# A change to a kernel

A Trainium2 kernel in raw Bass. Each change is traced through the code before it is run; then its result is given, and at the end why.

## The inputs

From the reference program:

~~~python
kernel_name = 'mk_vit_tower_d1_tok_img1024_r4_361add'
~~~

The reference program's inputs, by name, type and shape:

~~~text
x: float32 [16, 1, 1024, 256]
L0_tok_W1: float32 [256, 128]
L0_tok_b1: float32 [128]
L0_tok_W2: float32 [128, 1]
L0_tok_b2: float32 [1]
L0_attn_W_k: float32 [256, 256]
L0_attn_W_v: float32 [256, 256]
L0_attn_W_q: float32 [256, 256]
L0_ffn_W1: float32 [8, 1024, 256]
L0_ffn_b1: float32 [8, 1024]
L0_ffn_W2: float32 [8, 256, 1024]
L0_ffn_b2: float32 [8, 256]
~~~

## The kernel

This version passes the check below.

~~~python
import concourse.bass as bass
from concourse import mybir
from contextlib import ExitStack
STEPS, BATCH, DIM = 16, 1024, 256
HIDDEN = 128
BLOCKS, BLK = 32, 8
GROUPS, INTER = 8, 1024
LN_EPS, NORM_EPS = 1e-5, 1e-6
P = 128
KT = DIM // P
SLOTS = STEPS * BATCH // P
LANES = BATCH // P
PER_GROUP = SLOTS // GROUPS
QUAD = 4
PLANE = BLOCKS * BLK
STATE = BLK * PLANE
HALF = STATE // 2
OT = INTER // P
L_XT = 25
L_TOK = 23
L_XW = 14
L_SOFT = 15
L_LN1 = 11
L_KEY = 9
L_SUM = 6
L_SEED = 5
L_NORM = 4
L_INV = 3
L_RET = 2
L_DEL = 1
L_UPD = 0
L_QRY = -1
L_OUT = -2
L_LN2 = -6
L_FFN = -8
L_WC = 6
WC_PLAN = {0: ("product", 0, 0), 1: ("product", 0, 1), 2: ("transpose", 0, None),
           4: ("product", 1, 0), 5: ("product", 1, 1), 6: ("transpose", 1, None)}
FIRST_TURN, LAST_TURN = -L_XT, SLOTS - 1 - L_FFN
LOOP_FROM = 11
LOOP_TURNS = 16
LOOP_COUNT = (SLOTS - L_XT - LOOP_FROM) // LOOP_TURNS
LOOP_TO = LOOP_FROM + LOOP_COUNT * LOOP_TURNS
def vit_tower_kernel(nc, x_rows, x_cols, tok_w1, tok_b1, tok_w2, tok_b2, w_k, w_q, w_v,
                     ffn_w1, ffn_w2, ffn_b2, out):
    f32 = mybir.dt.float32
    i32 = mybir.dt.int32
    ALU = mybir.AluOpType
    ACT = mybir.ActivationFunctionType
    AX = mybir.AxisListType
    ctx = ExitStack()
    with ctx:
        def sb(name, shape, dt=f32):
            return ctx.enter_context(nc.sbuf_tensor(name, shape, dt))
        def pb(name, shape):
            return ctx.enter_context(nc.psum_tensor(name, shape, f32))
        def sem(name):
            return ctx.enter_context(nc.semaphore(name))
        state = sb("state", [P, LANES, STATE])
        ret_prod = sb("ret_prod", [P, STATE])
        out_prod = sb("out_prod", [P, STATE])
        xt_in = sb("xt_in", [P, 2, QUAD, KT, P])
        x_in = sb("x_in", [P, 2, QUAD, DIM])
        xw = sb("xw", [P, 16, DIM])
        xn = sb("xn", [P, 2, DIM])
        xnT = sb("xnT", [P, 16, KT, P])
        key = sb("key", [P, 8, DIM])
        key_sq = sb("key_sq", [P, 8, DIM])
        nkey = sb("nkey", [P, 4, DIM])
        deltaT = sb("deltaT", [P, 2, KT, P])
        silu = sb("silu", [P, 2, DIM])
        outT = sb("outT", [P, 2, KT, P])
        h2 = sb("h2", [P, 8, DIM])
        xn2 = sb("xn2", [P, 2, DIM])
        xn2T = sb("xn2T", [P, 2, KT, P])
        th = sb("th", [P, QUAD, P])
        w1g = sb("w1g", [P, OT, DIM + 1])
        w2g = sb("w2g", [P, OT, DIM])
        b2g = sb("b2g", [P, KT])
        wcT_half = sb("wcT_half", [P, DIM])
        wc_next = sb("wc_next", [P, KT, DIM])
        bc_next = sb("bc_next", [P, KT])
        wc = sb("wc", [P, KT, DIM])
        bc = sb("bc", [P, KT, P])
        wk_s = sb("wk_s", [P, KT, DIM])
        wq_s = sb("wq_s", [P, KT, DIM])
        wv_s = sb("wv_s", [P, KT, DIM])
        tw1 = sb("tw1", [P, KT, HIDDEN])
        tb1 = sb("tb1", [P, 1])
        tw2 = sb("tw2", [P, 1])
        tb2 = sb("tb2", [P, 1])
        ident = sb("ident", [P, P])
        eul = sb("eul", [P, QUAD])
        mone = sb("mone", [P, QUAD])
        mhalf = sb("mhalf", [P, QUAD])
        energy = sb("energy", [P, 2, QUAD])
        sm = sb("sm", [P, 3, QUAD])
        weight = sb("weight", [P, 2, QUAD])
        sum1 = sb("sum1", [P, 2])
        dev1 = sb("dev1", [P, DIM])
        raw2 = sb("raw2", [P, 2, 6])
        nmean1 = sb("nmean1", [P, 2, QUAD])
        dev_sq1 = sb("dev_sq1", [P, 2, QUAD])
        stat2 = sb("stat2", [P, 2, QUAD, 2])
        ve1 = sb("ve1", [P, QUAD])
        ve2 = sb("ve2", [P, QUAD])
        mr2 = sb("mr2", [P, QUAD])
        rstd1 = sb("rstd1", [P, 2, QUAD])
        rstd2 = sb("rstd2", [P, 2, QUAD])
        shift1 = sb("shift1", [P, 2, QUAD])
        shift2 = sb("shift2", [P, 2, QUAD])
        QB = QUAD * BLOCKS
        sumsq = sb("sumsq", [P, 2, QB])
        root = sb("root", [P, 3, QB])
        nt = sb("nt", [P, 4, QB])
        nnorm = sb("nnorm", [P, QB])
        nrecip = sb("nrecip", [P, 2, QB])
        warm = sb("warm", [P, 1])
        upd = pb("upd", [P, STATE])
        del_b = pb("del_b", [P, 512])
        qry_b = pb("qry_b", [P, 512])
        rec_b = pb("rec_b", [P, 512])
        frt_b = pb("frt_b", [P, 512])
        setup_in = sem("setup_in")
        ident_ok = sem("ident_ok")
        warm_ok = sem("warm_ok")
        xt_loaded = [sem("xt_loaded0"), sem("xt_loaded1")]
        x_loaded = [sem("x_loaded0"), sem("x_loaded1")]
        group_in = sem("group_in")
        stored = [sem(f"stored{i}") for i in range(4)]
        tok_ready = sem("tok_ready")
        th_ready = sem("th_ready")
        en_ready = sem("en_ready")
        e_ready = sem("e_ready")
        sm_step = sem("sm_step")
        xw_ready = sem("xw_ready")
        nmean1_ok = sem("nmean1_ok")
        stat1_ok = sem("stat1_ok")
        ln1_step = sem("ln1_step")
        xn_ready = sem("xn_ready")
        tr_ready = sem("tr_ready")
        xnT_ready = sem("xnT_ready")
        xn2T_ready = sem("xn2T_ready")
        key_b_ready = sem("key_b_ready")
        key_ready = sem("key_ready")
        ksq_ready = sem("ksq_ready")
        sumsq_ok = sem("sumsq_ok")
        seed_sh = sem("seed_sh")
        seed_ok = sem("seed_ok")
        newt = sem("newt")
        NEWT = 12
        nrec_ok = sem("nrec_ok")
        nkey_ok = sem("nkey_ok")
        ret_done = sem("ret_done")
        dT_ready = sem("dT_ready")
        dT_out = sem("dT_out")
        del_ready = sem("del_ready")
        outer_done = sem("outer_done")
        sum_done = sem("sum_done")
        state_new = sem("state_new")
        qry_ready = sem("qry_ready")
        outp_done = sem("outp_done")
        sqT_ready = sem("sqT_ready")
        silu_ready = sem("silu_ready")
        outT_ready = sem("outT_ready")
        ik_ready = sem("ik_ready")
        h2_ready = sem("h2_ready")
        raw2_ok = sem("raw2_ok")
        stat2_ok = sem("stat2_ok")
        ln2_step = sem("ln2_step")
        xn2_ready = sem("xn2_ready")
        y_ready = sem("y_ready")
        part_b_ready = sem("part_b_ready")
        part_ready = sem("part_ready")
        PARTS, PARTS_OUT = len(WC_PLAN), len(WC_PLAN) + KT
        wc_ready = sem("wc_ready")
        gp_past = sem("gp_past")
        dve_past = sem("dve_past")
        block = ctx.enter_context(nc.Block())
        SETUP_DMAS = 8
        class Turn:
            def __init__(self, it, n):
                self.it, self.n, self.static = it, n, isinstance(it, int)
            def has(self, lead):
                return not self.static or 0 <= self.n + lead < SLOTS
            def slot(self, lead):
                return self.n + lead
            def wait(self, eng, s, lead, per=1, part=None, start=0):
                c = per * (self.n + lead - start) + (per if part is None else part)
                if self.static:
                    c = min(c, per * (SLOTS - start))
                self._wait(eng, s, per * 16, c)
            def quad(self, lead):
                n = self.n + lead
                return n // QUAD if n % QUAD == 0 and self.has(lead) else None
            def wait_quad(self, eng, s, q, per, part):
                c = per * q + part
                self._wait(eng, s, per * 4, c)
            def _wait(self, eng, s, per_turn, c):
                assert self.static or c > 0
                if c > 0 or not self.static:
                    eng.wait_ge(s, per_turn * self.it + c)
        def first_step(t, lead):
            return t.static and t.slot(lead) < LANES
        def early(t):
            return t.static and t.n < -L_UPD
        def scorer_bank(t):
            return upd[:, 0:512] if early(t) else frt_b[:]
        def quads_over(n):
            return min(max((n + L_TOK) // QUAD, 0), SLOTS // QUAD)
        def parts_out(n):
            g, at = (n + L_WC) // PER_GROUP, (n + L_WC) % PER_GROUP
            done = sum(1 + (plan[2] == 1) for p, plan in WC_PLAN.items() if p <= at)
            return min(max(PARTS_OUT * g + done, 0), PARTS_OUT * GROUPS)
        def part_of(t):
            g, at = (t.n + L_WC) // PER_GROUP, (t.n + L_WC) % PER_GROUP
            if at not in WC_PLAN or (t.static and not 0 <= g < GROUPS):
                return g, 0, None
            return g, sum(p < at for p in WC_PLAN), WC_PLAN[at]
        def run(eng, turn):
            for n in range(FIRST_TURN, LOOP_FROM):
                turn(Turn(0, n))
            with eng.Fori(0, LOOP_COUNT) as it:
                for n in range(LOOP_FROM, LOOP_FROM + LOOP_TURNS):
                    turn(Turn(it, n))
            for n in range(LOOP_TO, LAST_TURN + 1):
                turn(Turn(0, n))
        def planes(ap):
            return ap.rearrange("p (j n i) -> p j n i", n=BLOCKS, i=BLK)
        @block.sync
        def _(sp):
            sp.dma_start(tw1[:], tok_w1).then_inc(setup_in, 16)
            sp.dma_start(tb1[:], tok_b1).then_inc(setup_in, 16)
            sp.dma_start(tw2[:], tok_w2).then_inc(setup_in, 16)
            sp.dma_start(tb2[:], tok_b2.broadcast_to([P, 1])).then_inc(setup_in, 16)
            def load_group(g):
                sp.dma_start(w1g[:], ffn_w1[g]).then_inc(group_in, 16)
                sp.dma_start(w2g[:], ffn_w2[g]).then_inc(group_in, 16)
                sp.dma_start(b2g[:], ffn_b2[g]).then_inc(group_in, 16)
            def turn(t):
                q = t.quad(L_XT)
                if q is not None:
                    t.wait(sp, tok_ready, L_XT - QUAD - 1)
                    sp.dma_start(xt_in[:, q % 2], x_cols[4 * t.it + q]).then_inc(xt_loaded[q % 2], 16)
                if t.n == FIRST_TURN:
                    sp.dma_start(wk_s[:], w_k).then_inc(setup_in, 16)
                    sp.dma_start(wq_s[:], w_q).then_inc(setup_in, 16)
                    sp.dma_start(wv_s[:], w_v).then_inc(setup_in, 16)
                    load_group(0)
                q = t.quad(L_XW + QUAD)
                if q is not None:
                    t.wait(sp, xw_ready, L_XW - 1)
                    sp.dma_start(x_in[:, q % 2], x_rows[4 * t.it + q]).then_inc(x_loaded[q % 2], 16)
                if t.n % PER_GROUP == 3 and 0 <= t.n // PER_GROUP < GROUPS - 1:
                    g = t.n // PER_GROUP + 1
                    sp.wait_ge(part_ready, PARTS_OUT * (t.it + g))
                    load_group(t.it + g)
                if t.has(L_FFN):
                    s = t.slot(L_FFN)
                    t.wait(sp, y_ready, L_FFN)
                    sp.dma_start(out[16 * t.it + s], h2[:, s % 8]).then_inc(stored[s % 4], 16)
            run(sp, turn)
            for i in range(4):
                sp.wait_ge(stored[i], 16 * SLOTS // 4)
        @block.gpsimd
        def _(gp):
            nc.gpsimd.memset(ident[:], 0.0).then_inc(ident_ok, 1)
            gp.wait_ge(ident_ok, 1)
            nc.gpsimd.affine_select(out=ident[:], in_=ident[:], compare_op=ALU.not_equal, fill=1.0, base=0,
                                    pattern=[[-1, P]], channel_multiplier=1).then_inc(ident_ok, 1)
            nc.gpsimd.memset(eul[:], 2.718281828459045).then_inc(ident_ok, 1)
            nc.gpsimd.memset(mone[:], -1.0).then_inc(ident_ok, 1)
            nc.gpsimd.memset(mhalf[:], -0.5).then_inc(ident_ok, 1)
            gp.wait_ge(ident_ok, 5)
            def layer_norm_1(t, q, lead):
                t.wait(gp, stat1_ok, lead + QUAD - 1)
                t.wait(gp, xn_ready, lead - QUAD - 1)
                gp.sem_inc(gp_past, 1)
                b = q % 2
                nc.gpsimd.tensor_scalar(ve1[:], dev_sq1[:, b], 1.0 / DIM, LN_EPS, ALU.mult,
                                        ALU.add).then_inc(ln1_step, 1)
                t.wait_quad(gp, ln1_step, q, 3, 1)
                nc.gpsimd.tensor_tensor(rstd1[:, b], ve1[:], mhalf[:], ALU.pow).then_inc(ln1_step, 1)
                t.wait_quad(gp, ln1_step, q, 3, 2)
                nc.gpsimd.tensor_tensor(shift1[:, b], nmean1[:, b], rstd1[:, b], ALU.mult).then_inc(ln1_step, 1)
            def layer_norm_2(t, q, lead):
                t.wait(gp, stat2_ok, lead + QUAD - 1)
                t.wait(gp, xn2_ready, lead - QUAD - 1)
                gp.sem_inc(gp_past, 1)
                b = q % 2
                nc.gpsimd.tensor_scalar(ve2[:], stat2[:, b, :, 1], 1.0, LN_EPS, ALU.mult,
                                        ALU.add).then_inc(ln2_step, 1)
                t.wait_quad(gp, ln2_step, q, 4, 1)
                nc.gpsimd.tensor_tensor(rstd2[:, b], ve2[:], mhalf[:], ALU.pow).then_inc(ln2_step, 1)
                t.wait_quad(gp, ln2_step, q, 4, 2)
                nc.gpsimd.tensor_tensor(mr2[:], stat2[:, b, :, 0], rstd2[:, b], ALU.mult).then_inc(ln2_step, 1)
                t.wait_quad(gp, ln2_step, q, 4, 3)
                gp.sem_inc(gp_past, 1)
                nc.gpsimd.tensor_scalar(shift2[:, b], mr2[:], -1.0, 0.0, ALU.mult, ALU.add).then_inc(ln2_step, 1)
            def square_sums(t, q):
                t.wait(gp, ksq_ready, L_SUM + QUAD - 1)
                sq = key_sq[:, (q % 2) * QUAD:(q % 2 + 1) * QUAD]
                for i, width in enumerate((DIM // 2, DIM // 4)):
                    nc.gpsimd.tensor_tensor(sq[:, :, 0:width], sq[:, :, 0:width], sq[:, :, width:2 * width],
                                            ALU.add).then_inc(sumsq_ok, 1)
                    t.wait_quad(gp, sumsq_ok, q, 3, i + 1)
                nc.gpsimd.tensor_tensor(sumsq[:, q % 2].rearrange("p (s n) -> p s n", n=BLOCKS), sq[:, :, 0:BLOCKS],
                                        sq[:, :, BLOCKS:2 * BLOCKS], ALU.add).then_inc(sumsq_ok, 1)
            def softmax(t, q):
                t.wait_quad(gp, e_ready, q, 1, 1)
                t.wait(gp, xw_ready, L_SOFT - QUAD - 1)
                b = q % 2
                nc.gpsimd.tensor_tensor(sm[:, 0], energy[:, b], energy[:, b], ALU.subtract).then_inc(sm_step, 1)
                t.wait_quad(gp, sm_step, q, 4, 1)
                nc.gpsimd.tensor_tensor(sm[:, 1], eul[:], sm[:, 0], ALU.pow).then_inc(sm_step, 1)
                t.wait_quad(gp, sm_step, q, 4, 2)
                nc.gpsimd.tensor_tensor(sm[:, 2], sm[:, 1], mone[:], ALU.pow).then_inc(sm_step, 1)
                t.wait_quad(gp, sm_step, q, 4, 3)
                nc.gpsimd.tensor_tensor(weight[:, b], sm[:, 1], sm[:, 2], ALU.mult).then_inc(sm_step, 1)
            def key_norm(t, q):
                b = q % 2
                s = sumsq[:, b]
                k = [0]
                tt, ts = nc.gpsimd.tensor_tensor, nc.gpsimd.tensor_scalar
                def step(op, dst, *args):
                    if op is ts:
                        gp.sem_inc(gp_past, 1)
                    op(dst, *args).then_inc(newt, 1)
                    k[0] += 1
                    if k[0] < NEWT:
                        t.wait_quad(gp, newt, q, NEWT, k[0])
                t.wait_quad(gp, seed_ok, q, 1, 1)
                step(tt, nt[:, 0], root[:, 0], root[:, 0], ALU.mult)
                step(tt, nt[:, 1], nt[:, 0], s, ALU.mult)
                step(ts, nt[:, 2], nt[:, 1], 0.375, -1.25, ALU.mult, ALU.add)
                step(tt, nt[:, 3], nt[:, 2], nt[:, 1], ALU.mult)
                step(ts, nt[:, 2], nt[:, 3], 1.0, 1.875, ALU.mult, ALU.add)
                step(tt, root[:, 1], root[:, 0], nt[:, 2], ALU.mult)
                step(tt, nt[:, 0], root[:, 1], root[:, 1], ALU.mult)
                step(tt, nt[:, 1], nt[:, 0], s, ALU.mult)
                step(ts, nt[:, 2], nt[:, 1], -0.5, 1.5, ALU.mult, ALU.add)
                step(tt, root[:, 2], root[:, 1], nt[:, 2], ALU.mult)
                step(tt, nt[:, 3], root[:, 2], s, ALU.mult)
                t.wait_quad(gp, nrec_ok, q - 1, 1, 1)
                step(ts, nnorm[:], nt[:, 3], -1.0, -NORM_EPS, ALU.mult, ALU.add)
                assert k[0] == NEWT
            def turn(t):
                if t.has(L_RET):
                    m = t.slot(L_RET)
                    q = m // QUAD
                    t.wait_quad(gp, nrec_ok, q, 1, 1)
                    t.wait(gp, key_ready, L_RET)
                    t.wait(gp, outer_done, L_RET - 4, per=2)
                    nc.gpsimd.tensor_tensor(
                        nkey[:, m % 4].rearrange("p (j n) -> p j n", n=BLOCKS),
                        key[:, m % 8].rearrange("p (j n) -> p j n", n=BLOCKS),
                        nrecip[:, q % 2, (m % QUAD) * BLOCKS:(m % QUAD + 1) * BLOCKS].unsqueeze(1)
                        .broadcast_to([P, BLK, BLOCKS]), ALU.mult).then_inc(nkey_ok, 1)
                if t.has(L_RET) and not first_step(t, L_RET):
                    t.wait(gp, nkey_ok, L_RET)
                    t.wait(gp, dT_ready, L_RET - 1)
                    for half in range(2):
                        t.wait(gp, state_new, L_RET - LANES, per=2, part=half + 1)
                        lo = half * HALF
                        nk = nkey[:, m % 4, half * P:(half + 1) * P]
                        nc.gpsimd.tensor_tensor(
                            ret_prod[:, lo:lo + HALF].rearrange("p (c i) -> p c i", i=BLK),
                            state[:, m % LANES, lo:lo + HALF].rearrange("p (c i) -> p c i", i=BLK),
                            nk.unsqueeze(2).broadcast_to([P, P, BLK]), ALU.mult).then_inc(ret_done, 1)
                q = t.quad(L_NORM)
                if q is not None:
                    key_norm(t, q)
                q = t.quad(L_SOFT)
                if q is not None:
                    softmax(t, q)
                q = t.quad(L_LN1)
                if q is not None:
                    layer_norm_1(t, q, L_LN1)
                q = t.quad(L_LN2)
                if q is not None:
                    layer_norm_2(t, q, L_LN2)
                q = t.quad(L_SUM)
                if q is not None:
                    square_sums(t, q)
            run(gp, turn)
        @block.tensor
        def _(pe):
            mm = nc.tensor.matmul
            def tr(dst, src, start=False, stop=False):
                return mm(dst, src, ident[:], start=start, stop=stop, is_transpose=True, skip_group_check=True)
            def plane_sums(prod, dst, done, t, lead, start, from_slot=0):
                for j in range(BLK):
                    if j % (BLK // 2) == 0:
                        t.wait(pe, done, lead, per=2, part=j // (BLK // 2) + 1, start=from_slot)
                    for h in range(KT):
                        col = j * PLANE + h * P
                        last = tr(dst[:, h * P:(h + 1) * P], prod[:, col:col + P],
                                  start=start and j == 0 and h == 0, stop=(j == BLK - 1))
                return last
            def scorer_read(t, back):
                t.wait(pe, th_ready, L_TOK - back)
                if not t.has(L_TOK - back):
                    pe.wait_ge(e_ready, quads_over(t.n - back))
                    pe.wait_ge(part_ready, parts_out(t.n - back))
            def turn(t):
                if t.has(L_OUT):
                    t.wait(pe, dT_out, L_DEL - 1)
                    plane_sums(out_prod, rec_b, outp_done, t, L_OUT, start=True).then_inc(sqT_ready, 1)
                if t.has(L_KEY) or t.has(L_FFN):
                    t.wait(pe, ksq_ready, L_KEY - 1)
                    if not t.has(L_KEY - 1):
                        t.wait(pe, xn2T_ready, L_FFN - 1)
                        scorer_read(t, 1)
                    if t.has(L_KEY):
                        s = t.slot(L_KEY)
                        t.wait(pe, xn_ready, L_KEY)
                        for k in range(KT):
                            last = tr(frt_b[:, k * P:(k + 1) * P], xn[:, s % 2, k * P:(k + 1) * P],
                                      start=(k == 0), stop=True)
                    if t.has(L_FFN):
                        s = t.slot(L_FFN)
                        t.wait(pe, xn2_ready, L_FFN)
                        for k in range(KT):
                            last = tr(frt_b[:, DIM + k * P:DIM + (k + 1) * P], xn2[:, s % 2, k * P:(k + 1) * P],
                                      start=(k == 0 and not t.has(L_KEY)), stop=True)
                    last.then_inc(tr_ready, 1)
                if t.has(L_QRY):
                    s = t.slot(L_QRY)
                    t.wait(pe, outp_done, L_QRY - 1, per=2)
                    for k in range(KT):
                        last = mm(qry_b[:, 0:DIM], xnT[:, s % 16, k, :], wq_s[:, k, :], start=(k == 0),
                                  stop=(k == KT - 1))
                    last.then_inc(qry_ready, 1)
                if t.has(L_OUT) or t.has(L_FFN):
                    t.wait(pe, outer_done, L_UPD, per=2)
                    if t.has(L_OUT):
                        s = t.slot(L_OUT)
                        t.wait(pe, outT_ready, L_OUT)
                        for h in range(KT):
                            last = tr(del_b[:, h * P:(h + 1) * P], outT[:, s % 2, h, :], start=(h == 0), stop=True)
                    if t.has(L_FFN):
                        s = t.slot(L_FFN)
                        if not t.has(L_DEL - 1):
                            t.wait(pe, h2_ready, L_OUT - 1)
                            t.wait(pe, y_ready, L_FFN - 1)
                        t.wait(pe, xn2T_ready, L_FFN)
                        if s % PER_GROUP == 0:
                            pe.wait_ge(wc_ready, 2 * (t.it + s // PER_GROUP + 1))
                        for k in range(KT):
                            mm(del_b[:, DIM:2 * DIM], xn2T[:, s % 2, k, :], wc[:, k, :],
                               start=(k == 0 and not t.has(L_OUT)), stop=False, skip_group_check=True)
                        for h in range(KT):
                            last = tr(del_b[:, DIM + h * P:DIM + (h + 1) * P], bc[:, h, :], stop=True)
                    last.then_inc(ik_ready, 1)
                g, part, plan = part_of(t)
                q = t.n + L_TOK - QUAD
                quad_over = q % QUAD == 0 and t.has(L_TOK - QUAD)
                opened = False
                if quad_over or t.has(L_TOK) or plan:
                    if t.n == -L_TOK:
                        pe.wait_ge(setup_in, 16 * 7)
                        pe.wait_ge(ident_ok, 2)
                    if early(t):
                        scorer_read(t, 1)
                    else:
                        t.wait(pe, xnT_ready, L_KEY)
                        t.wait(pe, xn2T_ready, L_FFN)
                bank = scorer_bank(t)
                if plan:
                    kind, h, c = plan
                    if part == 0:
                        pe.wait_ge(group_in, 48 * (t.it + g + 1))
                    if kind == "product":
                        for o in range(OT):
                            last = mm(bank[:, DIM:DIM + P + c], w2g[:, o, h * P:(h + 1) * P],
                                      w1g[:, o, c * P:(c + 1) * P + c], start=(o == 0), stop=(o == OT - 1),
                                      skip_group_check=True)
                    else:
                        pe.wait_ge(part_ready, PARTS_OUT * (t.it + g) + (h + 1) * PARTS_OUT // KT - 1)
                        for k in range(KT):
                            last = tr(bank[:, DIM + k * P:DIM + (k + 1) * P], wcT_half[:, k * P:(k + 1) * P],
                                      start=(k == 0), stop=True)
                    opened = True
                    last.then_inc(part_b_ready, 1)
                if quad_over:
                    for i in range(QUAD):
                        last = mm(bank[:, P + i:P + i + 1], th[:, i, :], tw2[:],
                                  start=(i == 0 and not opened), stop=True, skip_group_check=True)
                    opened = True
                    last.then_inc(en_ready, 1)
                if t.has(L_TOK):
                    s = t.slot(L_TOK)
                    if s % QUAD == 0:
                        pe.wait_ge(xt_loaded[s // QUAD % 2], 32 * t.it + 16 * (s // QUAD // 2 + 1))
                    for k in range(KT):
                        last = mm(bank[:, 0:P], tw1[:, k, :], xt_in[:, s // QUAD % 2, s % QUAD, k, :],
                                  start=(k == 0 and not opened), stop=(k == KT - 1), skip_group_check=True)
                    last.then_inc(tok_ready, 1)
                if t.has(L_DEL):
                    s = t.slot(L_DEL)
                    t.wait(pe, outT_ready, L_OUT)
                    for h in range(KT):
                        for k in range(KT):
                            last = mm(rec_b[:, h * P:(h + 1) * P], wv_s[:, k, h * P:(h + 1) * P], xnT[:, s % 16, k, :],
                               start=(h == 0 and k == 0), stop=(first_step(t, L_DEL) and k == KT - 1),
                               skip_group_check=True)
                    if not first_step(t, L_DEL):
                        last = plane_sums(ret_prod, rec_b, ret_done, t, L_DEL, start=False, from_slot=LANES)
                    last.then_inc(dT_ready, 1)
                if t.has(L_KEY):
                    s = t.slot(L_KEY)
                    t.wait(pe, xnT_ready, L_KEY)
                    t.wait(pe, xn2T_ready, L_FFN)
                    if not early(t):
                        scorer_read(t, 0)
                    for k in range(KT):
                        last = mm(frt_b[:, 0:DIM], xnT[:, s % 16, k, :], wk_s[:, k, :], start=(k == 0),
                                  stop=(k == KT - 1))
                    last.then_inc(key_b_ready, 1)
                if t.has(L_DEL):
                    s = t.slot(L_DEL)
                    t.wait(pe, dT_out, L_DEL)
                    t.wait(pe, outer_done, L_DEL - 1, per=2)
                    t.wait(pe, h2_ready, L_OUT)
                    t.wait(pe, y_ready, L_FFN)
                    for h in range(KT):
                        last = tr(del_b[:, h * P:(h + 1) * P], deltaT[:, s % 2, h, :], start=(h == 0), stop=True)
                    last.then_inc(del_ready, 1)
            run(pe, turn)
        @block.scalar
        def _(act):
            fn = nc.scalar.activation
            act.wait_ge(ident_ok, 2)
            fn(warm[:], ident[:, 0:1], ACT.Silu).then_inc(warm_ok, 1)
            def scorer(t):
                g, part, plan = part_of(t)
                q = t.n + L_TOK - QUAD
                quad_over = q % QUAD == 0 and t.has(L_TOK - QUAD)
                if plan or quad_over or t.has(L_TOK):
                    if t.n == -L_TOK:
                        act.wait_ge(setup_in, 16 * 7)
                    if plan:
                        act.wait_ge(part_b_ready, PARTS * (t.it + g) + part + 1)
                    if quad_over:
                        act.wait_ge(en_ready, 4 * t.it + q // QUAD + 1)
                    t.wait(act, tok_ready, L_TOK)
                bank = scorer_bank(t)
                if plan:
                    kind, h, c = plan
                    if part == 0 and (not t.static or g > 0):
                        act.wait_ge(wc_ready, 2 * (t.it + g))
                    if kind == "product":
                        fn(wcT_half[:, c * P:(c + 1) * P], bank[:, DIM:DIM + P], ACT.Copy).then_inc(part_ready, 1)
                        if c == 1:
                            fn(bc_next[:, h:h + 1], bank[:, DIM + P:DIM + P + 1], ACT.Identity,
                               bias=b2g[:, h:h + 1]).then_inc(part_ready, 1)
                    else:
                        fn(wc_next[:, :, h * P:(h + 1) * P],
                           bank[:, DIM:2 * DIM].rearrange("p (k c) -> p k c", k=KT), ACT.Copy).then_inc(part_ready, 1)
                if quad_over:
                    t.wait_quad(act, sm_step, q // QUAD - 2, 4, 4)
                    fn(energy[:, q // QUAD % 2], bank[:, P:P + QUAD], ACT.Identity, bias=tb2[:]).then_inc(e_ready, 1)
                if t.has(L_TOK):
                    s = t.slot(L_TOK)
                    fn(th[:, s % QUAD], bank[:, 0:P], ACT.Tanh, bias=tb1[:]).then_inc(th_ready, 1)
            def turn(t):
                if t.has(L_KEY):
                    s = t.slot(L_KEY)
                    qp = s // QUAD % 2
                    t.wait_quad(act, ln1_step, s // QUAD, 3, 3)
                    fn(xn[:, s % 2], xw[:, s % 16], ACT.Identity, scale=rstd1[:, qp, s % QUAD:s % QUAD + 1],
                       bias=shift1[:, qp, s % QUAD:s % QUAD + 1]).then_inc(xn_ready, 1)
                if t.has(L_FFN):
                    s = t.slot(L_FFN)
                    qp = s // QUAD % 2
                    t.wait_quad(act, ln2_step, s // QUAD, 4, 4)
                    fn(xn2[:, s % 2], h2[:, s % 8], ACT.Identity, scale=rstd2[:, qp, s % QUAD:s % QUAD + 1],
                       bias=shift2[:, qp, s % QUAD:s % QUAD + 1]).then_inc(xn2_ready, 1)
                if t.has(L_FFN) and t.slot(L_FFN) % PER_GROUP == 0:
                    g = t.slot(L_FFN) // PER_GROUP
                    act.wait_ge(part_ready, PARTS_OUT * (t.it + g + 1))
                    t.wait(act, y_ready, L_FFN - 1)
                    fn(wc[:], wc_next[:], ACT.Copy).then_inc(wc_ready, 1)
                    fn(bc[:], bc_next[:].unsqueeze(2).broadcast_to([P, KT, P]), ACT.Copy).then_inc(wc_ready, 1)
                if t.has(L_OUT):
                    s = t.slot(L_OUT)
                    t.wait(act, sqT_ready, L_OUT)
                    fn(silu[:, s % 2], rec_b[:, 0:DIM], ACT.Silu).then_inc(silu_ready, 1)
                if t.has(L_KEY) or t.has(L_FFN):
                    act.wait_ge(tr_ready, 16 * t.it + t.n + L_KEY + 1)
                    if t.has(L_FFN):
                        s = t.slot(L_FFN)
                        fn(xn2T[:, s % 2].rearrange("p k b -> p (k b)"), frt_b[:, DIM:2 * DIM],
                           ACT.Copy).then_inc(xn2T_ready, 1)
                    if t.has(L_KEY):
                        s = t.slot(L_KEY)
                        t.wait(act, qry_ready, L_KEY - 16)
                        fn(xnT[:, s % 16].rearrange("p k b -> p (k b)"), frt_b[:, 0:DIM],
                           ACT.Copy).then_inc(xnT_ready, 1)
                for half in range(2):
                    if half == 1:
                        scorer(t)
                    if t.has(L_UPD):
                        s = t.slot(L_UPD)
                        lo = half * HALF
                        if first_step(t, L_UPD):
                            t.wait(act, outer_done, L_UPD, per=2, part=half + 1)
                            fn(state[:, s % LANES, lo:lo + HALF], upd[:, lo:lo + HALF], ACT.Tanh,
                               scale=-1.0).then_inc(state_new, 1)
                        else:
                            t.wait(act, sum_done, L_UPD, per=2, part=half + 1, start=LANES)
                            fn(state[:, s % LANES, lo:lo + HALF], upd[:, lo:lo + HALF],
                               ACT.Tanh).then_inc(state_new, 1)
                if t.has(L_XW):
                    s = t.slot(L_XW)
                    qp, i = s // QUAD % 2, s % QUAD
                    if i == 0:
                        act.wait_ge(x_loaded[qp], 32 * t.it + 16 * (s // QUAD // 2 + 1))
                        t.wait_quad(act, sm_step, s // QUAD, 4, 4)
                        t.wait_quad(act, ln1_step, s // QUAD - 2, 3, 3)
                    t.wait(act, h2_ready, L_XW - 16)
                    fn(xw[:, s % 16], x_in[:, qp, i], ACT.Copy, scale=weight[:, qp, i:i + 1],
                       accum_out=sum1[:, s % 2:s % 2 + 1]).then_inc(xw_ready, 1)
                    t.wait(act, xw_ready, L_XW)
                    fn(nmean1[:, qp, i:i + 1], sum1[:, s % 2:s % 2 + 1], ACT.Copy,
                       scale=-1.0 / DIM).then_inc(nmean1_ok, 1)
                if t.has(L_DEL):
                    s = t.slot(L_DEL)
                    t.wait(act, dT_ready, L_DEL)
                    fn(deltaT[:, s % 2].rearrange("p h b -> p (h b)"), rec_b[:, 0:DIM], ACT.Copy).then_inc(dT_out, 1)
                if t.has(L_XW):
                    s = t.slot(L_XW)
                    qp, i = s // QUAD % 2, s % QUAD
                    t.wait(act, nmean1_ok, L_XW)
                    t.wait(act, stat1_ok, L_XW - 1)
                    fn(dev1[:], xw[:, s % 16], ACT.Square, bias=nmean1[:, qp, i:i + 1],
                       accum_out=dev_sq1[:, qp, i:i + 1]).then_inc(stat1_ok, 1)
                if t.has(L_KEY):
                    s = t.slot(L_KEY)
                    t.wait(act, key_b_ready, L_KEY)
                    t.wait(act, nkey_ok, L_KEY - 8)
                    fn(key[:, s % 8], frt_b[:, 0:DIM], ACT.Copy).then_inc(key_ready, 1)
                    if s % QUAD == 0:
                        t.wait_quad(act, sumsq_ok, s // QUAD - 2, 3, 3)
                    fn(key_sq[:, s % 8], frt_b[:, 0:DIM], ACT.Square).then_inc(ksq_ready, 1)
            run(act, turn)
        @block.vector
        def _(dve):
            tt = nc.vector.tensor_tensor
            def turn(t):
                if t.has(L_UPD):
                    s = t.slot(L_UPD)
                    t.wait(dve, nkey_ok, L_UPD)
                    t.wait(dve, del_ready, L_UPD)
                    nk = nkey[:, s % 4].rearrange("p (j n) -> p j n", n=BLOCKS)
                    delta = del_b[:, 0:DIM].rearrange("p (n i) -> p n i", i=BLK)
                    JH = BLK // 2
                    for half in range(2):
                        t.wait(dve, state_new, L_UPD - 1, per=2, part=half + 1)
                        tt(planes(upd[:, half * HALF:(half + 1) * HALF]),
                           delta.unsqueeze(1).broadcast_to([P, JH, BLOCKS, BLK]),
                           nk[:, half * JH:(half + 1) * JH].unsqueeze(3).broadcast_to([P, JH, BLOCKS, BLK]),
                           ALU.mult).then_inc(outer_done, 1)
                if t.has(L_OUT):
                    s = t.slot(L_OUT)
                    t.wait(dve, silu_ready, L_OUT)
                    tt(outT[:, s % 2].rearrange("p h b -> p (h b)"), rec_b[:, 0:DIM], silu[:, s % 2],
                       ALU.mult).then_inc(outT_ready, 1)
                if t.has(L_UPD):
                    s = t.slot(L_UPD)
                    for half in range(0 if first_step(t, L_UPD) else 2):
                        lo = half * HALF
                        t.wait(dve, outer_done, L_UPD, per=2, part=half + 1)
                        tt(upd[:, lo:lo + HALF], state[:, s % LANES, lo:lo + HALF], upd[:, lo:lo + HALF],
                           ALU.subtract).then_inc(sum_done, 1)
                if t.has(L_OUT) or t.has(L_FFN):
                    dve.wait_ge(ik_ready, 16 * t.it + t.n + L_OUT + 1)
                if t.has(L_OUT):
                    s = t.slot(L_OUT)
                    t.wait_quad(dve, stored[s % 4], (s - 8) // 4, 16, 16)
                    tt(h2[:, s % 8], del_b[:, 0:DIM], xw[:, s % 16], ALU.add).then_inc(h2_ready, 1)
                if t.has(L_FFN):
                    s = t.slot(L_FFN)
                    tt(h2[:, s % 8], del_b[:, DIM:2 * DIM], h2[:, s % 8], ALU.add).then_inc(y_ready, 1)
                if t.has(L_OUT):
                    s = t.slot(L_OUT)
                    t.wait(dve, h2_ready, L_OUT)
                    nc.vector.bn_stats(raw2[:, s % 2], h2[:, s % 8]).then_inc(raw2_ok, 1)
                if t.has(L_QRY):
                    s = t.slot(L_QRY)
                    t.wait(dve, qry_ready, L_QRY)
                    t.wait(dve, sqT_ready, L_QRY - 1)
                    for half in range(2):
                        lo = half * HALF
                        t.wait(dve, state_new, L_QRY, per=2, part=half + 1)
                        tt(out_prod[:, lo:lo + HALF].rearrange("p (c i) -> p c i", i=BLK),
                           state[:, s % LANES, lo:lo + HALF].rearrange("p (c i) -> p c i", i=BLK),
                           qry_b[:, half * P:(half + 1) * P].unsqueeze(2).broadcast_to([P, P, BLK]),
                           ALU.mult).then_inc(outp_done, 1)
                if t.has(L_OUT):
                    s = t.slot(L_OUT)
                    t.wait(dve, raw2_ok, L_OUT)
                    if s % QUAD == 0:
                        t.wait_quad(dve, ln2_step, s // QUAD - 2, 4, 4)
                    dve.sem_inc(dve_past, 1)
                    nc.vector.bn_aggr(stat2[:, s // QUAD % 2, s % QUAD], raw2[:, s % 2]).then_inc(stat2_ok, 1)
                q = t.quad(L_INV)
                if q is not None:
                    t.wait_quad(dve, newt, q, NEWT, NEWT)
                    t.wait(dve, nkey_ok, L_INV - QUAD - 1)
                    nc.vector.reciprocal(nrecip[:, q % 2], nnorm[:]).then_inc(nrec_ok, 1)
                q = t.quad(L_SEED)
                if q is not None:
                    t.wait_quad(dve, sumsq_ok, q, 3, 3)
                    t.wait_quad(dve, newt, q - 1, NEWT, NEWT)
                    nc.vector.tensor_scalar(nt[:, 3].bitcast(i32), sumsq[:, q % 2].bitcast(i32), 1, None,
                                            ALU.logical_shift_right).then_inc(seed_sh, 1)
                    t.wait_quad(dve, seed_sh, q, 1, 1)
                    nc.vector.tensor_scalar(root[:, 0].bitcast(i32), nt[:, 3].bitcast(i32), -1.0, float(0x5f3759df),
                                            ALU.mult, ALU.add).then_inc(seed_ok, 1)
            run(dve, turn)
def kernel(x, L0_tok_W1, L0_tok_b1, L0_tok_W2, L0_tok_b2, L0_attn_W_k, L0_attn_W_v, L0_attn_W_q,
           L0_ffn_W1, L0_ffn_b1, L0_ffn_W2, L0_ffn_b2):
    import numpy as np
    import concourse.bacc as bacc
    from concourse import mybir
    from concourse.bass_utils import run_bass_kernel_spmd
    rows = np.asarray(x).reshape(SLOTS, P, DIM)
    x_rows = rows.reshape(SLOTS // QUAD, QUAD, P, DIM).transpose(0, 2, 1, 3)
    x_cols = rows.reshape(SLOTS // QUAD, QUAD, P, KT, P).transpose(0, 4, 1, 3, 2)
    def jn(w):
        return np.asarray(w).reshape(BLOCKS, BLK, KT, P).transpose(3, 2, 1, 0).reshape(P, KT, DIM)
    arrays = {
        "x_rows": x_rows,
        "x_cols": x_cols,
        "tok_w1": np.asarray(L0_tok_W1).reshape(KT, P, HIDDEN).transpose(1, 0, 2),
        "tok_b1": np.asarray(L0_tok_b1).reshape(P, 1),
        "tok_w2": np.asarray(L0_tok_W2),
        "tok_b2": np.asarray(L0_tok_b2).reshape(1, 1),
        "w_k": jn(L0_attn_W_k),
        "w_q": jn(L0_attn_W_q),
        "w_v": np.asarray(L0_attn_W_v).reshape(DIM, KT, P).transpose(2, 1, 0),
        "ffn_w1": np.concatenate([np.asarray(L0_ffn_W1).reshape(GROUPS, P, OT, DIM),
                                  np.asarray(L0_ffn_b1).reshape(GROUPS, P, OT, 1)], axis=3),
        "ffn_w2": np.asarray(L0_ffn_W2).transpose(0, 2, 1).reshape(GROUPS, P, OT, DIM),
        "ffn_b2": np.asarray(L0_ffn_b2).reshape(GROUPS, KT, P).transpose(0, 2, 1),
    }
    arrays = {name: np.ascontiguousarray(a) for name, a in arrays.items()}
    nc = bacc.Bacc("TRN2", target_bir_lowering=False, num_devices=1)
    args = [nc.dram_tensor(name, a.shape, mybir.dt.float32, kind="ExternalInput").ap() for name, a in arrays.items()]
    out = nc.dram_tensor("out", (SLOTS, P, DIM), mybir.dt.float32, kind="ExternalOutput").ap()
    by_name = dict(zip(arrays, args))
    vit_tower_kernel(nc, out=out, **by_name)
    r = run_bass_kernel_spmd(nc, [arrays], core_ids=[0])
    return r.results[0]["out"].reshape(STEPS, BATCH, DIM)
~~~

## The check

Each version is built for the chip and then run in the instruction-level simulator with its race detector on. The run must end, and the outputs must be finite and agree with the reference within bounds. A version can fail by a data race, a semaphore race, a deadlock, NaN or inf, wrong values, a read of memory that it has not written, or a refusal by the build. The simulator fills memory that was never written with NaN and refuses most reads of bytes that still belong to an earlier tile.

## Change 1, to the kernel above

~~~diff
--- before.py
+++ after.py
@@ -205,7 +205,9 @@
         def early(t):
             return t.static and t.n < -L_UPD
         def scorer_bank(t):
-            return upd[:, 0:512] if early(t) else frt_b[:]
+            return upd[:, t.n % 2 * 512:(t.n % 2 + 1) * 512] if early(t) else frt_b[:]
+        def key_bank(t):
+            return qry_b if early(t) else frt_b
         def quads_over(n):
             return min(max((n + L_TOK) // QUAD, 0), SLOTS // QUAD)
         def parts_out(n):
@@ -350,7 +352,7 @@
                     q = m // QUAD
                     t.wait_quad(gp, nrec_ok, q, 1, 1)
                     t.wait(gp, key_ready, L_RET)
-                    t.wait(gp, outer_done, L_RET - 4, per=2)
+                    t.wait(gp, outer_done, L_RET - 4)
                     nc.gpsimd.tensor_tensor(
                         nkey[:, m % 4].rearrange("p (j n) -> p j n", n=BLOCKS),
                         key[:, m % 8].rearrange("p (j n) -> p j n", n=BLOCKS),
@@ -407,7 +409,10 @@
                     t.wait(pe, dT_out, L_DEL - 1)
                     plane_sums(out_prod, rec_b, outp_done, t, L_OUT, start=True).then_inc(sqT_ready, 1)
                 if t.has(L_KEY) or t.has(L_FFN):
-                    t.wait(pe, ksq_ready, L_KEY - 1)
+                    if early(t):
+                        t.wait(pe, xnT_ready, L_KEY - 1)
+                    else:
+                        t.wait(pe, ksq_ready, L_KEY - 1)
                     if not t.has(L_KEY - 1):
                         t.wait(pe, xn2T_ready, L_FFN - 1)
                         scorer_read(t, 1)
@@ -432,7 +437,7 @@
                                   stop=(k == KT - 1))
                     last.then_inc(qry_ready, 1)
                 if t.has(L_OUT) or t.has(L_FFN):
-                    t.wait(pe, outer_done, L_UPD, per=2)
+                    t.wait(pe, outer_done, L_UPD)
                     if t.has(L_OUT):
                         s = t.slot(L_OUT)
                         t.wait(pe, outT_ready, L_OUT)
@@ -461,7 +466,7 @@
                         pe.wait_ge(setup_in, 16 * 7)
                         pe.wait_ge(ident_ok, 2)
                     if early(t):
-                        scorer_read(t, 1)
+                        scorer_read(t, 2)
                     else:
                         t.wait(pe, xnT_ready, L_KEY)
                         t.wait(pe, xn2T_ready, L_FFN)
@@ -511,16 +516,18 @@
                     s = t.slot(L_KEY)
                     t.wait(pe, xnT_ready, L_KEY)
                     t.wait(pe, xn2T_ready, L_FFN)
-                    if not early(t):
+                    if early(t):
+                        t.wait(pe, ksq_ready, L_KEY - 1)
+                    else:
                         scorer_read(t, 0)
                     for k in range(KT):
-                        last = mm(frt_b[:, 0:DIM], xnT[:, s % 16, k, :], wk_s[:, k, :], start=(k == 0),
+                        last = mm(key_bank(t)[:, 0:DIM], xnT[:, s % 16, k, :], wk_s[:, k, :], start=(k == 0),
                                   stop=(k == KT - 1))
                     last.then_inc(key_b_ready, 1)
                 if t.has(L_DEL):
                     s = t.slot(L_DEL)
                     t.wait(pe, dT_out, L_DEL)
-                    t.wait(pe, outer_done, L_DEL - 1, per=2)
+                    t.wait(pe, outer_done, L_DEL - 1)
                     t.wait(pe, h2_ready, L_OUT)
                     t.wait(pe, y_ready, L_FFN)
                     for h in range(KT):
@@ -532,6 +539,19 @@
             fn = nc.scalar.activation
             act.wait_ge(ident_ok, 2)
             fn(warm[:], ident[:, 0:1], ACT.Silu).then_inc(warm_ok, 1)
+            def normalise(t):
+                if t.has(L_KEY):
+                    s = t.slot(L_KEY)
+                    qp = s // QUAD % 2
+                    t.wait_quad(act, ln1_step, s // QUAD, 3, 3)
+                    fn(xn[:, s % 2], xw[:, s % 16], ACT.Identity, scale=rstd1[:, qp, s % QUAD:s % QUAD + 1],
+                       bias=shift1[:, qp, s % QUAD:s % QUAD + 1]).then_inc(xn_ready, 1)
+                if t.has(L_FFN):
+                    s = t.slot(L_FFN)
+                    qp = s // QUAD % 2
+                    t.wait_quad(act, ln2_step, s // QUAD, 4, 4)
+                    fn(xn2[:, s % 2], h2[:, s % 8], ACT.Identity, scale=rstd2[:, qp, s % QUAD:s % QUAD + 1],
+                       bias=shift2[:, qp, s % QUAD:s % QUAD + 1]).then_inc(xn2_ready, 1)
             def scorer(t):
                 g, part, plan = part_of(t)
                 q = t.n + L_TOK - QUAD
@@ -564,18 +584,8 @@
                     s = t.slot(L_TOK)
                     fn(th[:, s % QUAD], bank[:, 0:P], ACT.Tanh, bias=tb1[:]).then_inc(th_ready, 1)
             def turn(t):
-                if t.has(L_KEY):
-                    s = t.slot(L_KEY)
-                    qp = s // QUAD % 2
-                    t.wait_quad(act, ln1_step, s // QUAD, 3, 3)
-                    fn(xn[:, s % 2], xw[:, s % 16], ACT.Identity, scale=rstd1[:, qp, s % QUAD:s % QUAD + 1],
-                       bias=shift1[:, qp, s % QUAD:s % QUAD + 1]).then_inc(xn_ready, 1)
-                if t.has(L_FFN):
-                    s = t.slot(L_FFN)
-                    qp = s // QUAD % 2
-                    t.wait_quad(act, ln2_step, s // QUAD, 4, 4)
-                    fn(xn2[:, s % 2], h2[:, s % 8], ACT.Identity, scale=rstd2[:, qp, s % QUAD:s % QUAD + 1],
-                       bias=shift2[:, qp, s % QUAD:s % QUAD + 1]).then_inc(xn2_ready, 1)
+                if not early(t):
+                    normalise(t)
                 if t.has(L_FFN) and t.slot(L_FFN) % PER_GROUP == 0:
                     g = t.slot(L_FFN) // PER_GROUP
                     act.wait_ge(part_ready, PARTS_OUT * (t.it + g + 1))
@@ -604,7 +614,7 @@
                         s = t.slot(L_UPD)
                         lo = half * HALF
                         if first_step(t, L_UPD):
-                            t.wait(act, outer_done, L_UPD, per=2, part=half + 1)
+                            t.wait(act, outer_done, L_UPD)
                             fn(state[:, s % LANES, lo:lo + HALF], upd[:, lo:lo + HALF], ACT.Tanh,
                                scale=-1.0).then_inc(state_new, 1)
                         else:
@@ -635,14 +645,17 @@
                     t.wait(act, stat1_ok, L_XW - 1)
                     fn(dev1[:], xw[:, s % 16], ACT.Square, bias=nmean1[:, qp, i:i + 1],
                        accum_out=dev_sq1[:, qp, i:i + 1]).then_inc(stat1_ok, 1)
+                if t.static and early(Turn(0, t.n + 1)):
+                    normalise(Turn(0, t.n + 1))
                 if t.has(L_KEY):
                     s = t.slot(L_KEY)
                     t.wait(act, key_b_ready, L_KEY)
                     t.wait(act, nkey_ok, L_KEY - 8)
-                    fn(key[:, s % 8], frt_b[:, 0:DIM], ACT.Copy).then_inc(key_ready, 1)
+                    bank = key_bank(t)
+                    fn(key[:, s % 8], bank[:, 0:DIM], ACT.Copy).then_inc(key_ready, 1)
                     if s % QUAD == 0:
                         t.wait_quad(act, sumsq_ok, s // QUAD - 2, 3, 3)
-                    fn(key_sq[:, s % 8], frt_b[:, 0:DIM], ACT.Square).then_inc(ksq_ready, 1)
+                    fn(key_sq[:, s % 8], bank[:, 0:DIM], ACT.Square).then_inc(ksq_ready, 1)
             run(act, turn)
         @block.vector
         def _(dve):
@@ -654,13 +667,9 @@
                     t.wait(dve, del_ready, L_UPD)
                     nk = nkey[:, s % 4].rearrange("p (j n) -> p j n", n=BLOCKS)
                     delta = del_b[:, 0:DIM].rearrange("p (n i) -> p n i", i=BLK)
-                    JH = BLK // 2
-                    for half in range(2):
-                        t.wait(dve, state_new, L_UPD - 1, per=2, part=half + 1)
-                        tt(planes(upd[:, half * HALF:(half + 1) * HALF]),
-                           delta.unsqueeze(1).broadcast_to([P, JH, BLOCKS, BLK]),
-                           nk[:, half * JH:(half + 1) * JH].unsqueeze(3).broadcast_to([P, JH, BLOCKS, BLK]),
-                           ALU.mult).then_inc(outer_done, 1)
+                    t.wait(dve, state_new, L_UPD - 1, per=2)
+                    tt(planes(upd[:]), delta.unsqueeze(1).broadcast_to([P, BLK, BLOCKS, BLK]),
+                       nk.unsqueeze(3).broadcast_to([P, BLK, BLOCKS, BLK]), ALU.mult).then_inc(outer_done, 1)
                 if t.has(L_OUT):
                     s = t.slot(L_OUT)
                     t.wait(dve, silu_ready, L_OUT)
@@ -670,7 +679,7 @@
                     s = t.slot(L_UPD)
                     for half in range(0 if first_step(t, L_UPD) else 2):
                         lo = half * HALF
-                        t.wait(dve, outer_done, L_UPD, per=2, part=half + 1)
+                        t.wait(dve, outer_done, L_UPD)
                         tt(upd[:, lo:lo + HALF], state[:, s % LANES, lo:lo + HALF], upd[:, lo:lo + HALF],
                            ALU.subtract).then_inc(sum_done, 1)
                 if t.has(L_OUT) or t.has(L_FFN):
~~~

### Trace

**Step 1. The hunks in order.**
1. `scorer_bank` now alternates early turns between `upd[:, 0:512]` and `upd[:, 512:1024]`. New `key_bank` gives `qry_b` early and `frt_b` later.
2. The `nkey` write waits on `outer_done` with a count of 1 per slot.
3. The early transpose wait changes from `ksq_ready` to `xnT_ready`.
4. The shared `del_b` wait on `outer_done` becomes 1 per slot.
5. The early scorer wait on PE goes from `scorer_read(t, 1)` to `scorer_read(t, 2)`.
6. The key matmul uses `key_bank`, with an early `ksq_ready` wait.
7. The `del_b` delta transpose waits 1 per slot.
8. `normalise` is split out of the ACT turn and, for early turns, runs at the end of the turn before.
9. The first-step tanh waits 1 per slot.
10. ACT reads the key from `key_bank`.
11. DVE does the outer product in one instruction with one `outer_done` increment.
12. The subtraction waits 1 per slot.

**Step 2. The `outer_done` recount (hunks 2, 4, 7, 9, 11, 12).** There is one increment per slot: `ALU.mult).then_inc(outer_done, 1)`. The waiters are GpSimd `L_RET - 4`, PE `L_UPD`, PE `L_DEL - 1`, ACT first step, and DVE subtraction; all five now use `per=1`. In the loop `_wait` uses `per * 16` per trip, and 16 slots pass per trip, so the counts agree. The product waits for `state_new` with `per=2` and the default part 2, so both halves of the previous slot's tanh are done before all four banks are overwritten. In the first steps, ACT half 0 and half 1 both wait for the same whole product. Does DVE turn n then wait on anything later than itself? It needs `state_new` of slot n-1, from ACT turn n-1, which needs `sum_done` of slot n-1, already issued on DVE. No cycle is seen here.

**Step 3. The operands of the one-piece product.** `planes(upd[:])` is [P, 8, 32, 8], and both inputs are broadcast to the same shape. One input is in PSUM (`del_b`) and one in SBUF (`nkey`), which the Trainium skill's PSUM page allows, as at most one tensor input comes from PSUM. The output is fp32 over four banks written by DVE, and the one-bank limit concerns a matmul. Legal.

**Step 4. Early key in `qry_b` (hunks 3, 6, 10).** At n = -9 the key of slot 0 goes to `qry_b[:, 0:256]`. At n = -8 PE waits `ksq_ready` for slot 0 before writing slot 1, so ACT's two reads are over. The last early write is n = -1, slot 8. The first query matmul is n = 1, slot 0; PE at n = 0 and n = 1 takes the non-early branch `t.wait(pe, ksq_ready, L_KEY - 1)`, which at n = 0 covers slot 8. Then `qry_b` is free. `frt_b` in early turns holds only transposes, and `xnT_ready` for slot n+8 is the read of the previous one. Both readings close.

**Step 5. The moved `normalise` (hunk 8).** For turn m it runs at the end of ACT turn m-1 when m < 0, and turn 0 still runs it at its own start, so each slot is done once. Slot 0 (m = -9) runs in ACT turn -10 and waits `ln1_step` of quad 0. GpSimd makes that in turn -11, from `stat1_ok` of slots 0 to 3, and slot 3 is ACT turn -11. Those come earlier, so it does not hang. Overwriting `xn[:, s % 2]` two slots on comes after `tr_ready` in ACT's turn m-1, which covers slot m+8, beyond the replaced slot m+7. No hazard.

**Step 6. The scorer bank and turn 0.** In turn n PE writes the bank that turn n-2 used, after `th_ready` of slot n+21. That tanh is the last ACT read of that bank, so the bank itself is safe. DVE's first product overwrites all of `upd`; it waits `del_ready` of slot 0, which PE gives after `dT_out` of slot 0, and ACT issues that after its turn -1 scorer. ScalarE is strict FIFO, and the bank is released.

**Step 7. Does the same wait protect anything besides the bank?** The quad-end matmuls read SBUF, too: `last = mm(bank[:, P + i:P + i + 1], th[:, i, :], tw2[:], ...)` for i = 0 to 3, when `q = t.n + L_TOK - QUAD` is a multiple of 4. Take n = -19: q = 0, so `th[:, 0..3]` of slots 0 to 3 are read. ACT writes slot 3 by `fn(th[:, s % QUAD], bank[:, 0:P], ACT.Tanh, ...)` in turn -20.

The wait is `t.wait(pe, th_ready, L_TOK - back)` with back = 2: c = -19 + 21 + 1 = 3. It proves slots 0, 1 and 2 only. Before the change back = 1 gave c = 4, which also proved slot 3.

**Step 8. Is there another wait on PE at n = -19 that covers slot 3?** `t.has(L_OUT)`, `L_KEY`, `L_FFN`, `L_QRY` and `L_DEL` are all false there: -19 + 9 is negative. `part_of` gives g = -1 or below, so there is no plan. The `setup_in` wait belongs to n = -23. The `xt_loaded` wait comes after the quad matmuls and concerns a DMA. `ident_ok` is passed. ACT's slot 3 tanh itself waits on `tok_ready` 4, which PE raises at the end of turn -20, immediately before the quad matmuls. Nothing orders the write of `th[:, 3]` with the fourth matmul's read. The same hole appears at n = -15 (c = 7, slot 7 needed) and n = -11 (c = 11, slot 11 needed).

**Step 9. The later quad ends.** At n = -7, PE first waits `xn_ready` of slot 2 for its transpose, raised by ACT at the end of turn -8, after the scorer of turn -8, so `th[:, 3]` of slot 15 is covered. n = -3 is likewise covered. From n = 0 the non-early branch waits `xnT_ready` of ACT's own turn. The fault is confined to -19, -15 and -11.

**Step 10. Weighing.** The read of `th[:, 3]` at n = -19 is unordered with ACT's write on every schedule, and it is the first fault met. If PE gets there first it would read never-filled bytes, so a refusal for unwritten memory (G) or NaN (E) is the alternative face of the same hole. At -15 and -11 the bytes would be stale. The race detector should report the missing order between the PE read and the ACT write of `th`, so a data race is the forecast.

Verdict before the run: it fails with a data race (chance of passing: 4 in 100).

### Result

The version failed with a data race.

~~~text
RaceCondition: Single-core race (core 0)
WRITE(th) without proper synchronization with prior op READ(th) which is PE instruction #12, but this WRITE is only synchronized with PE instructions through #8.
Prior Instruction I-2333 :  PE Matmult out=[dt.float32@upd_set+643:[[2048, 128], [1, 1]]] in=[dt.float32@tw2_set:[[1, 128], [1, 1]], dt.float32@th_set+384:[[512, 128], [1, 128]]] start_tensor_calc=False stop_tensor_calc=True tile_size=(128, 128) tile_position=(0, 0)  update:S[en_ready]++1
Current Instruction I-7578 : ACT Activation wait:S[tok_ready]>=4 out=[dt.float32@th_set+384:[[512, 128], [1, 128]]] in=[dt.float32@upd_set:[[2048, 128], [1, 128]], dt.float32@tb1_set:[[1, 128], [1, 1]], 1, 0] func=ActivationFunctionType.Tanh  update:S[th_ready]++1
~~~

## Trying a fix

Steps 7 and 8 found it: I-2333 reads `th_set+384`, `th[:, 3]`, into `upd_set+643`, column 512 + 131, at n = -19. I-7578 writes slot 3 after `tok_ready>=4`, PE #8; the read is #12. Quad-end turns need `scorer_read(t, 1)`, which also mends -15 and -11.

~~~diff
--- before.py
+++ after.py
@@ -467,5 +467,5 @@
                         pe.wait_ge(ident_ok, 2)
                     if early(t):
-                        scorer_read(t, 2)
+                        scorer_read(t, 1 if quad_over else 2)
                     else:
                         t.wait(pe, xnT_ready, L_KEY)
~~~

At n = -19, -15 and -11 the count becomes 4, 8 and 12, so the newest `th` slot is written before the quad matmuls read it. Other early turns keep the two-bank lead. The awaited tanh belongs to ACT's previous turn, whose `tok_ready` PE has already raised, so no cycle forms. The remaining risk is a second fault hidden in the moved `normalise`, the `qry_b` handover or the `outer_done` recount; recounting these showed none. Chance of passing: 88 in 100.

The patched version passed the check.

The pass confirms the cause; the patched version was not run on a chip. The patch cures the fault. It gives up the two-turn lead at n = -19, -15 and -11. The forecast's "Other early turns keep the two-bank lead" is false at n = -7 and -3, where `quad_over` is true as well; there `xn_ready` already covered the newest slot. No other place needs mending. The `outer_done`, `qry_b` and `normalise` hunks were not tested alone.

## Why change 1 failed

The deciding rule, from the message and the code, is that a semaphore path must order the two accesses. A wait that releases a bank two turns back does not order the newest `th` slot. In the passing kernel `scorer_read(t, 1)` did both: it released the single bank and covered the tanh of the turn before.

On a chip the order is missing too. The code forms `energy[:, b], energy[:, b], ALU.subtract`, so finite stale bytes cancel; only NaN or inf in them would reach the output (not run). Harm is unclear.

The trace in hindsight. The forecast of a data race was right. Step 7 decided it, and step 8 excluded another wait at n = -19; steps 8 and 9 hold on recount for -15, -11, -7 and -3. Step 2 is false in part: `state_new` of slot n-1 "needs `sum_done` of slot n-1" only from slot 8 on; slots 0 to 7 wait on `outer_done`. Its conclusion, no cycle, stands. Steps 1, 5 and 9 put `normalise` at the end of the ACT turn; from turn -9 on it stands before that turn's key reads, which changes none of their conclusions. The result settles the order left open in step 10: the read came first, and the run ended with the race report. The patched version passed, so the check found no second fault behind the first. Nothing rested on omitted lines.

To carry over. When a wait is loosened, for instance because a buffer is now double-buffered, list every other access that the same wait ordered, and check for each, at every turn, that a semaphore path still orders it.
